# A change to a kernel

A Trainium2 kernel in raw Bass. Each change is traced through the code before it is run; then its result is given, and at the end why.

## The inputs

The reference program's inputs, by name, type and shape:

~~~text
x: float32 [4, 512, 512]
fside_BxS2xS2_0: float32 [4, 512, 512]
ctx_1024: float32 [4, 512, 256]
L0_attn_w_qa: float32 [512, 384]
L0_attn_q_norm_w: float32 [384]
L0_attn_w_qb: float32 [384, 3072]
L0_attn_w_kva: float32 [512, 192]
L0_attn_kv_norm_w: float32 [128]
L0_attn_w_kvb: float32 [128, 4096]
L0_attn_w_o: float32 [2048, 512]
L0_ffn_router_w: float32 [8, 512]
L0_ffn_w1: float32 [8, 512, 128]
L0_ffn_w2: float32 [8, 128, 512]
L0_ffn_w3: float32 [8, 512, 128]
~~~

## The kernel

This version passes the check below. Parts that the changes do not touch are left out, as marked.

~~~python
import concourse.bass as bass
from concourse import mybir
from contextlib import ExitStack
import math
B, L, D = 4, 512, 512
P = 128
TB = L // P
NT = B * TB
DC = D // P
H, DN, DR, DV = 16, 128, 64, 128
QL, KVL = 384, 128
QC = QL // P
AW = QL + KVL + DR
# ... lines 14 to 17 left out
PSCALE = 4096.0
ROUND = 12582912.0
QMAX = 127.0
def decoder_layer(nc, x, fside, ctxw, w_qa, q_norm_w, w_qb, w_kva, kv_norm_w, w_kvb, w_o,
                  router_w, w1, w2, w3, rope_tab, out):
    fp32, fp16, bf16, u32 = mybir.dt.float32, mybir.dt.float16, mybir.dt.bfloat16, mybir.dt.uint32
    ALU, ACT, AX = mybir.AluOpType, mybir.ActivationFunctionType, mybir.AxisListType
    RMAX = bass.bass_isa.ReduceOp.max
    es = ExitStack()
    def sem(name):
        return es.enter_context(nc.semaphore(name))
    def at(t, off, n):
        return t[:, off:off + n] if isinstance(off, int) else t[:, bass.ds(off, n)]
    x1_dram = nc.dram_tensor("x_after_attention", (B, L, D), fp32, kind="Internal").ap()
    with es:
        ident16 = es.enter_context(nc.sbuf_tensor("ident16", [P, P], fp16))
# ... lines 34 to 36 left out
        scal = es.enter_context(nc.sbuf_tensor("scal", [P, 40], fp32))
        banks = [es.enter_context(nc.psum_tensor(f"bank{i}", [P, 512], fp32)) for i in range(8)]
        half = scal[:, 0:4]
        phalf = scal[:, 4:8]
        amax = scal[:, 8:13]
        amx = scal[:, 13:18]
        ainv = scal[:, 18:23]
        uk = scal[:, 23:24]
        sc_exp = scal[:, 24:25]
        sc_y = scal[:, 25:26]
        sc_kr = scal[:, 26:27]
# ... lines 48 to 53 stand in the diff
        def take(cols, dt=fp32):
            words = cols if dt in (fp32, u32) else (cols + 1) // 2
            a = arena[:, place[0]:place[0] + words]
            place[0] += words
            assert place[0] <= ARENA, place
            return a if dt == fp32 else a.bitcast(dt)
        WA = take(2 * DC * AW, fp16)
        WQ = take(2 * QC * H * DN, fp16)
        WR = take(2 * QC * H * DR, fp16)
        early_free = place[0]
# ... lines 64 to 84 stand in the diff
        CF = take(QL + KVL)
        CH = take(2 * (QL + KVL), fp16)
        KF = take(2 * DR)
        KN = take(3 * P, fp16)
        st6 = take(6)
        mv = take(2)
        small = take(32)
        NEGM, NB, SUM, RC = (small[:, 2 * k:2 * k + 2] for k in range(4))
        R4 = small[:, 8:10]
        rstd = small[:, 10:11]
# ... lines 95 to 114 stand in the diff
        normed = sem("normed")
        amax_done, amax_all, units = sem("amax_done"), sem("amax_all"), sem("units")
        wa_hi, wa_lo = sem("wa_hi"), sem("wa_lo")
        hw_hi, hw_lo = sem("hw_hi"), sem("hw_lo")
        hw_t, hw_teb, hw_tek = sem("hw_t"), sem("hw_teb"), sem("hw_tek")
        hw_q, hw_o = sem("hw_q"), sem("hw_o")
        hw_qh, hw_ql, hw_oh, hw_ol = sem("hw_qh"), sem("hw_ql"), sem("hw_oh"), sem("hw_ol")
        dve_set = sem("dve_set")
        xt_in, ln_stat, ln_agg, ln_var, ln_rstd, xn_made, xn_hi, xn_lo = (
            sem(n) for n in ("xt_in", "ln_stat", "ln_agg", "ln_var", "ln_rstd", "xn_made", "xn_hi", "xn_lo"))
        xn_t, xn_te, qa_mm, kv_mm, sq_done, sv_made, srq_made = (
            sem(n) for n in ("xn_t", "xn_te", "qa_mm", "kv_mm", "sq_done", "sv_made", "srq_made"))
# ... lines 127 to 135 left out
        y_mm, y_added, xa_in, xa_out = sem("y_mm"), sem("y_added"), sem("xa_in"), sem("xa_out")
        TRI = ((0, 0), (0, 1), (1, 0))
# ... lines 138 to 165 stand in the diff
            return QN[:, (h * 2 + hl) * L + tok:(h * 2 + hl) * L + tok + n]
        def qr(par, kind, tok, n):
            return QR[:, (par * 3 + kind) * L + tok:(par * 3 + kind) * L + tok + n]
        def pt(hp, hl, kt, q, n):
            o = ((hp * 2 + hl) * TB + kt) * L + q
            return PT[:, o:o + n]
# ... lines 172 to 193 left out
        XALL = arena[:, XALL_AT:XALL_AT + NT * D]
        place[0] = 0
        WF = [take(TB * D) for _ in range(2)]
        WC = [take(TB * INNER) for _ in range(2)]
        W1S = take(E * D)
        assert place[0] <= early_free
        W3S = take(E * D)
        W1B, W3B, W2B = (take(E * D, bf16) for _ in range(3))
        moe = place[0]
# ... lines 203 to 211 stand in the diff
        QXT = [take(DC * L, bf16) for _ in range(2)]
        QWT = [take(DC * L, bf16) for _ in range(2)]
# ... lines 214 to 216 left out
        RT = take(DC * E)
# ... lines 218 to 221 left out
        XM, WM = [t[:, 48:52] for t in sm], [t[:, 52:56] for t in sm]
# ... lines 223 to 225 left out
        place[0] = moe
# ... lines 227 to 260 left out
        def later_sync(sp):
            def load_weights(u, l, b, after=None):
                w, s, done = ((fside, WF, wf_in), (ctxw, WC, wc_in))[l]
                if after is not None:
                    sp.wait_ge(w_q, after * TB + TB)
                    sp.wait_ge(done, 32)
                sp.dma_start(s[u].rearrange("p (t n) -> p t n", t=TB),
                             w[b].rearrange("(t p) n -> p t n", p=P)).then_inc(done, 16)
            sp.wait_ge(qn_mm, 2 * NPAIR)
# ... lines 270 to 275 left out
            sp.wait_ge(y_added, NPAIR)
# ... lines 277 to 320 left out
        def later_act(act):
# ... lines 322 to 327 left out
            def quantised(r, l, u, kind):
                wid, li = LIN[l][0], layer_of(r, l, u)
                c = wid // P
                made, rounded, tr, te, dst = ((x_q, qx_r, x_t, x_te, QXT), (w_q, qw_r, w_t, w_te, QWT))[kind]
                stride = wid if kind == 0 else D
                rows = (NX[u] if l == 0 else AG[u]) if kind == 0 else HF[u]
# ... lines 334 to 378 left out
        def later_dve(dve):
# ... lines 380 to 387 left out
            def norm_batch(r, u):
                s = r * 2 + u
                X = at(XALL, batch_of(r, u) * TB * D, TB * D)
# ... lines 391 to 433 left out
            def quantise(r, l, u, kind):
                wid, li = LIN[l][0], layer_of(r, l, u)
                vlink = chain(v_own, r * 8 + (l * 4 + kind * 2 + u), 5)
                src = (NX[u] if l == 0 else AG[u]) if kind == 0 else (WF[u] if l == 0 else WC[u])
                dst, sc, made = ((src, XM[u], x_q), (HF[u], WM[u], w_q))[kind]
# ... lines 439 to 460 left out
            def outputs(r, l, u):
# ... lines 462 to 471 left out
                if l == 1:
                    dve.wait_ge(l_out, li * TB + TB)
                    X = at(XALL, batch_of(r, u) * TB * D, TB * D)
# ... lines 475 to 556 left out
        def later_pe(pe):
            def channels(r, l, u):
                wid, li = LIN[l][0], layer_of(r, l, u)
                W, src = (WF[u], NX[u]) if l == 0 else (WC[u], AG[u])
# ... lines 561 to 673 left out
            hidden_t(NT - 1)
            down(NT - 1)
# ... lines 676 to 720 stand in the diff
                load_xt(4 * b + 4)
                load_xt(4 * b + 5)
                load_xt(4 * b + 6)
                store_xa(b - 1)
                load_xa(b)
                load_xt(4 * b + 7)
            store_xa(2)
            load_xa(3)
            later_sync(sp)
        @block.gpsimd
        def _(pool):
            pool.memset(half, -0.5).then_inc(const_made, 1)
            pool.memset(phalf, 0.5).then_inc(const_made, 1)
            pool.memset(eone, math.e).then_inc(const_made, 1)
# ... lines 735 to 748 stand in the diff
            def prep_norm(n):
                pool.wait_ge(sv_made, n + 1)
                pool.tensor_tensor(srq, sv, half[:, 0:2], ALU.pow).then_inc(srq_pow, 1)
            def bias(G, g):
                pool.wait_ge(s_max, G + 1)
                pool.tensor_tensor(NB[:, g % 2:g % 2 + 1], NEGM[:, g % 2:g % 2 + 1], sc_exp, ALU.mult)\
                    .then_inc(s_bias, 1)
            def rope_sum(i):
                pool.wait_ge(r_rot, i + 1)
                pool.tensor_tensor(RT1, RT1, RT2, ALU.add).then_inc(r_sum, 1)
# ... lines 759 to 764 left out
            def pair(i, j, first=False, last=False, prep=None):
                for g in range(8):
# ... lines 767 to 772 left out
                    if prep is not None and j == 0:
                        if g == 0:
# ... lines 775 to 788 stand in the diff
            later_pool(pool)
# ... lines 790 to 797 stand in the diff
                    act.wait_ge(hw_lo, h - 1)
                    act.wait_ge(hw_t, 2 * h - 2)
                B3 = SB.rearrange("p (c h n) -> p c h n", c=QC, h=H)
# ... lines 801 to 841 stand in the diff
                act.wait_ge(kv_mm, n + 1)
                act.activation(square_out[:, QL:QL + KVL], banks[Y_BANK][:, 0:KVL], ACT.Square,
                               accum_out=ssq[:, 1:2]).then_inc(sq_done, 1)
            def prep_scale(n):
                act.wait_ge(srq_made, n + 1)
                if not (isinstance(n, int) and n == 0):
                    act.wait_ge(ch_lo, n)
                act.activation(CF[:, 0:QL], banks[P_BANK][:, 0:QL], ACT.Copy, scale=srq[:, 0:1])
                act.activation(CF[:, QL:QL + KVL], banks[Y_BANK][:, 0:KVL], ACT.Copy,
                               scale=srq[:, 1:2]).then_inc(cf_made, 1)
            def prep_cn(n, par, tile):
                act.wait_ge(ch_lo, n + 1)
                act.activation(part_cn(par, tile), CH.rearrange("p (l c) -> p l c", l=2)[:, :, QL:QL + KVL],
                               ACT.Copy).then_inc(cn_made, 1)
# ... lines 856 to 864 left out
            def pt_evac(i, g):
# ... lines 866 to 869 left out
                hp = (g >> 2) & 1
                dst = PT[:, hp * 4096:(hp + 1) * 4096].rearrange("p (l k q) -> p l k q", l=2, k=TB)
                src = bank16[T_BANK].rearrange("p (l k q) -> p l k q", l=2, k=TB)
                act.activation(dst[:, :, 0:k + 1, k * P:(k + 1) * P], src[:, :, 0:k + 1, :],
                               ACT.Copy).then_inc(pt_te, 1)
            def out_hi(Hd, gpar, slot):
                act.wait_ge(pv_mm, Hd + 1)
                act.activation(ot(gpar, 0, slot, 0, L), banks[O_BANK][:, :], ACT.Copy).then_inc(o_hi, 1)
            def qn_hi_(Hd, h):
                act.wait_ge(qn_mm, Hd + 1)
                act.activation(qn(h, 0, 0, L), banks[Q_BANK][:, :], ACT.Copy).then_inc(qn_hi, 1)
            def rope_hi(i):
# ... lines 882 to 886 left out
                act.activation(v[:, :, 0, :], RT1.rearrange("p (a d) -> p a d", d=DR), ACT.Copy).then_inc(r_hi, 1)
            def pair(i, j, first=False, last=False, prep=None):
                G = 8 * i
                for g in range(8):
# ... lines 891 to 904 left out
                    if prep is not None and j == 0:
                        if g == 0:
                            prep_hi(prep[0])
                        if g == 2:
                            prep_te(prep[0])
# ... lines 910 to 914 left out
                        pt_evac(i, g - 2)
                    elif not first:
# ... lines 917 to 928 stand in the diff
            out_hi(2 * NPAIR - 2, 1, GH - 2)
            pt_evac(NPAIR - 1, 6)
# ... lines 931 to 934 left out
        def _(dve):
            n_set = [0]
            def own(ins):
# ... lines 938 to 1018 stand in the diff
                dve.wait_ge(ln_agg, n + 1)
# ... lines 1020 to 1026 stand in the diff
            def prep_var(n):
                dve.wait_ge(sq_done, n + 1)
                dve.tensor_scalar(sv[:, 0:1], ssq[:, 0:1], ua2[:, 0:1], 1e-6, ALU.mult, ALU.add)
                dve.tensor_scalar(sv[:, 1:2], ssq[:, 1:2], ua2[:, 1:2], 1e-6, ALU.mult, ALU.add).then_inc(sv_made, 1)
            def prep_srq(n):
                dve.wait_ge(srq_pow, n + 1)
                dve.tensor_scalar(srq, srq, amx[:, 0:1], None, ALU.mult).then_inc(srq_made, 1)
            def prep_rope(n, tile):
# ... lines 1035 to 1043 left out
                dve.tensor_tensor(KF[:, DR + 32:DR + 64], ps[:, KVL:KVL + 32], sin1, ALU.mult).then_inc(kr_own, 1)
            def prep_rope_sum(n):
# ... lines 1046 to 1048 left out
                dve.tensor_scalar(KF[:, DR:2 * DR], KF[:, 0:DR], sc_kr, None, ALU.mult).then_inc(kr_own, 1)
                dve.wait_ge(kr_own, 4 * n + 3)
                dve.tensor_copy(KN[:, 0:DR], KF[:, DR:2 * DR])
                dve.tensor_copy(KN[:, P:P + DR], KF[:, DR:2 * DR])
                dve.tensor_copy(KN[:, 2 * P + DR:3 * P], KF[:, DR:2 * DR]).then_inc(kr_own, 1)
                dve.wait_ge(kr_own, 4 * n + 4)
                dve.tensor_tensor(KN[:, DR:P], KF[:, DR:2 * DR], KN[:, 0:DR], ALU.subtract).then_inc(kr_made, 1)
            def prep_split(n):
                dve.wait_ge(cf_made, n + 1)
                if not (isinstance(n, int) and n == 0):
                    dve.wait_ge(ct_t, n)
                    dve.wait_ge(cn_made, n)
# ... lines 1061 to 1072 stand in the diff
                dve.wait_ge(s_mm, G + 1)
                dve.tensor_reduce(NEGM[:, g % 2:g % 2 + 1], banks[S_BANKS[g % 2]][:, 0:n], AX.X, ALU.max,
                                  negate=True).then_inc(s_max, 1)
            def normalise(G, g):
                n, k = ((g & 3) + 1) * P, g % 2
                dve.wait_ge(s_exp, G + 1)
                dve.reciprocal(RC[:, k:k + 1], SUM[:, k:k + 1]).then_inc(s_rc, 1)
                dve.wait_ge(s_rc, G + 1)
                dve.tensor_scalar(R4[:, k:k + 1], RC[:, k:k + 1], PSCALE, None, ALU.mult).then_inc(s_r4, 1)
# ... lines 1082 to 1088 left out
                dve.scalar_tensor_tensor(out=lo, in0=p, scalar=R4[:, k:k + 1], in1=hi, op0=ALU.mult,
                                         op1=ALU.subtract).then_inc(s_lo, 1)
            def out_lo(Hd, gpar, slot):
                dve.wait_ge(o_hi, Hd + 1)
                dve.tensor_tensor(ot(gpar, 1, slot, 0, L), banks[O_BANK][:, :], ot(gpar, 0, slot, 0, L),
                                  ALU.subtract).then_inc(o_lo, 1)
            def qn_lo_(Hd, h):
                dve.wait_ge(qn_hi, Hd + 1)
                dve.tensor_tensor(qn(h, 1, 0, L), banks[Q_BANK][:, :], qn(h, 0, 0, L), ALU.subtract).then_inc(qn_lo, 1)
# ... lines 1098 to 1108 left out
            def rope_out_hi(i, par):
                dve.wait_ge(r_th, i + 1)
                dve.tensor_copy(QR[:, par * 1536:par * 1536 + 1024], bank16[R_BANK]).then_inc(r_teh, 1)
            def rope_out_lo(i, par):
                dve.wait_ge(r_tl, i + 1)
                dve.tensor_copy(QR[:, par * 1536 + 1024:(par + 1) * 1536],
                                bank16[Q_BANK][:, 0:L]).then_inc(r_tel, 1)
            def add_y(q):
                dve.wait_ge(y_mm, q + 1)
                dve.wait_ge(xa_in, 16 * (q >> 3) + 16)
# ... lines 1119 to 1121 left out
            def pair(i, j, first=False, last=False, prep=None):
                G = 8 * i
                for g in range(8):
# ... lines 1125 to 1148 left out
                    if prep is not None and j == 0:
                        if g == 0:
                            prep_xn(prep[0])
                        if g == 1:
                            prep_lo(prep[0])
# ... lines 1154 to 1159 left out
                            prep_split(prep[0])
                    if prep is not None and j == 1 and g == 1:
# ... lines 1162 to 1177 stand in the diff
            qn_lo_(0, 0)
            walk(dve, pair)
# ... lines 1180 to 1182 left out
            for q in range(NPAIR - 5, NPAIR):
                add_y(q)
# ... lines 1185 to 1227 stand in the diff
                for lo, wid, bank, done in ((0, QL, P_BANK, qa_mm), (QL, KVL + DR, Y_BANK, kv_mm)):
                    k = 0
                    for c in range(DC):
                        for a, b in TRI:
                            w = (b * DC + c) * AW + lo
                            last = pe.matmul(banks[bank][:, 0:wid], XNT[:, (a * DC + c) * P:(a * DC + c + 1) * P],
# ... lines 1234 to 1243 stand in the diff
                    pe.wait_ge(r_teh, i + 1)
                for a in range(3):
                    last = pe.transpose(bank16[R_BANK][:, a * P:(a + 1) * P], KN[:, a * P:(a + 1) * P],
                                        ident16[:, :])
                last.then_inc(kr_t, 1)
# ... lines 1249 to 1270 left out
            def rope_t_lo(i):
# ... lines 1272 to 1276 left out
                bank = bank16[Q_BANK]
# ... lines 1278 to 1293 left out
            def scores(i, j, g):
                h, k, bp = g >> 2, g & 3, (i >> 3) & 1
                n, bank = (k + 1) * P, banks[S_BANKS[g % 2]]
# ... lines 1297 to 1310 left out
                pe.matmul(bank[:, q:n], identb[:, :], maskb[:, :], start=False, stop=True).then_inc(s_mm, 1)
# ... lines 1312 to 1347 left out
            def pair(i, j, first=False, last=False, prep=None):
                for g in range(8):
# ... lines 1350 to 1377 left out
                            project(i - back, heads, prep if j == 0 else None)
                    if g >= 2:
# ... lines 1380 to 1393 stand in the diff
            rope_t_lo(0)
            nope_mm(0, 0)
# ... lines 1396 to 1403 left out
def rope_table():
# ... lines 1405 to 1411 left out
    scale = 0.1 * math.log(factor) + 1.0
# ... lines 1413 to 1434 left out
~~~

## The check

Each version is built for the chip and then run in the instruction-level simulator with its race detector on. The run must end, and the outputs must be finite and agree with the reference within bounds. A version can fail by a data race, a semaphore race, a deadlock, NaN or inf, wrong values, a read of memory that it has not written, or a refusal by the build. The simulator fills memory that was never written with NaN and refuses most reads of bytes that still belong to an earlier tile. The race detector takes semaphore waits and drains, with what follows from them, as order. Queue order serves between TensorE's matmuls and transposes, except in the row-tile case below; on another engine it does not order a compute instruction's write after an earlier compute instruction's read, whatever the distance. It also counts as data races, when nothing orders them, two engines on one PSUM bank and 32-partition quadrant, reads included; two matmuls from different row tiles of one tiling mode into one bank and quadrant; and two Pool instructions in which different Q7 cores both read or both write the same 16 partitions, the cores being counted from each operand's start partition. A wait on an engine's compute instruction covers its earlier compute instructions. Most reads of SBUF or PSUM bytes last written under another tensor's name are refused, padding included.

## Change 1, to the kernel above

~~~diff
--- before.py
+++ after.py
@@ -48,6 +48,8 @@
         ua2 = scal[:, 27:29]
         eone = scal[:, 29:30]
         zerof = scal[:, 30:31]
+        qnw, knw = scal[:, 34:37], scal[:, 37:38]
+        amaxq = scal[:, 31:34]
         ARENA = 52200
         arena = es.enter_context(nc.sbuf_tensor("arena", [P, ARENA], fp32))
         place = [0]
@@ -64,21 +66,25 @@
         WO = take(2 * H * D, fp16)
         ROPE = take(2 * TB * 2 * DR)
         fixed = place[0]
-        CT = take(2 * 2 * (QC + 1) * L, fp16)
-        CN = take(2 * 2 * TB * KVL, fp16)
-        KR = take(2 * 3 * L, fp16)
         OT = take(2 * 2 * GH * L, fp16)
+        CT_N, CN_N, KR_N = 2 * (QC + 1) * L, 2 * TB * KVL, 3 * L
+        ODD_AT = 2 * place[0]
+        take(CT_N + CN_N + KR_N, fp16)
+        RT1, RT2 = take(TB * 2 * DR), take(TB * 2 * DR)
+        PF = take(2 * L)
+        PH = take(2 * 2 * L, fp16)
         XA_AT = place[0]
         XA = take(TB * D)
+        RH = take(TB * 2 * 2 * DR, fp16)
+        PT = take(2 * 2 * TB * L, fp16)
+        prepared = place[0]
+        EVEN_AT = 2 * place[0]
+        take(CT_N + CN_N + KR_N, fp16)
+        arena16 = arena[:, :].bitcast(fp16)
         XT = take(D)
         QN = take(2 * 2 * L, fp16)
         QR = take(2 * 3 * L, fp16)
-        RT1, RT2 = take(TB * 2 * DR), take(TB * 2 * DR)
-        RH = take(TB * 2 * 2 * DR, fp16)
         RL = take(TB * 2 * DR, fp16)
-        PF = take(2 * L)
-        PH = take(2 * 2 * L, fp16)
-        PT = take(2 * 2 * TB * L, fp16)
         XN = take(D)
         XH = take(2 * D, fp16)
         XNT = take(2 * D, fp16)
@@ -95,20 +101,20 @@
         ssq, sv, srq = small[:, 12:14], small[:, 14:16], small[:, 16:18]
         veps = small[:, 18:19]
         carry = small[:, 19:20]
-        square_out = take(QL + KVL)
-        end_attn = place[0]
+        square_out = take(QL + KVL, fp16)
+        SO = arena[:, early_free:early_free + H * D]
         place[0] = fixed
-        SA = take(DC * AW)
         SB = take(QC * H * (DN + DR))
         SK = take(H * (DN + DV))
-        SO = take(H * D)
-        qnw, knw = take(QC), take(1)
         HB = take(2 * 2 * QC * DN, fp16)
         HK = take(2 * 2 * 2 * P, fp16)
+        assert place[0] <= XA_AT
+        place[0] = XA_AT + TB * D
+        SA = take(DC * AW)
         HO = take(2 * 2 * D, fp16)
-        HBT = take(2 * QC * P, fp16)
-        HKT = take(2 * 2 * P, fp16)
-        place[0] = end_attn
+        HBT = take(2 * 2 * QC * P, fp16)
+        HKT = take(2 * 2 * 2 * P, fp16)
+        assert place[0] <= prepared
         const_made = sem("const_made")
         tab_in = sem("tab_in")
         wa_in, wb_in, wk_in, wo_in, nw_in = (sem(n) for n in ("wa_in", "wb_in", "wk_in", "wo_in", "nw_in"))
@@ -138,28 +144,31 @@
         S_BANKS, T_BANK, O_BANK, Y_BANK, Q_BANK, R_BANK, P_BANK = (0, 1), 2, 3, 4, 5, 6, 7
         bank16 = [b_[:, :].bitcast(fp16) for b_ in banks]
         bankb = [b_[:, :].bitcast(bf16) for b_ in banks]
-        def part(t, rows, par, tile):
-            v = t.rearrange("p (g a q) -> p g a q", g=2, a=rows)
+        def place_of(par):
             if isinstance(par, int):
-                return v[:, par, :, tile * P:(tile + 1) * P]
-            return v[:, bass.ds(par, 1), :, bass.ds(tile * P, P)].rearrange("p g a q -> p (g a) q")
+                return ODD_AT if par else EVEN_AT
+            return ((par + 1) & 1) * (EVEN_AT - ODD_AT) + ODD_AT
+        def rows_of(par, first, n, rows, tile):
+            v = at(arena16, place_of(par) + first, n).rearrange("p (a q) -> p a q", a=rows)
+            return v[:, :, tile * P:(tile + 1) * P] if isinstance(tile, int) else v[:, :, bass.ds(tile * P, P)]
+        def part_ct(par, tile):
+            return rows_of(par, 0, CT_N, 2 * (QC + 1), tile)
         def part_cn(par, tile):
-            v = CN.rearrange("p (g l t c) -> p g l t c", g=2, l=2, t=TB)
-            if isinstance(par, int):
-                return v[:, par, :, tile, :]
-            return v[:, bass.ds(par, 1), :, bass.ds(tile, 1), :].rearrange("p g l t c -> p (g l) (t c)")
+            return rows_of(par, CT_N, CN_N, 2, tile)
+        def part_kr(par, tile):
+            return rows_of(par, CT_N + CN_N, KR_N, 3, tile)
         def ct(par, hl, chunk, tok, n):
-            return at(CT, par * (2 * 4 * L) + (hl * 4 + chunk) * L + tok, n)
+            return at(arena16, place_of(par) + ((hl * 4 + chunk) * L + tok), n)
         def cn(par, hl, tile):
-            return at(CN, par * (2 * TB * P) + (hl * TB + tile) * P, P)
+            return at(arena16, place_of(par) + (CT_N + (hl * TB + tile) * P), P)
         def kr(par, kind, tok, n):
-            return at(KR, par * (3 * L) + kind * L + tok, n)
+            return at(arena16, place_of(par) + (CT_N + CN_N + kind * L + tok), n)
         def wq(hl, chunk, head):
             return at(WQ, (hl * QC + chunk) * H * DN + head * DN, DN)
         def wr(hl, chunk, pair):
             return at(WR, (hl * QC + chunk) * H * DR + pair * 2 * DR, 2 * DR)
         def wo(hl, head):
-            return at(WO, (hl * H + head) * D, D)
+            return at(WO, head * (2 * D) + hl * D, D)
         def ot(gpar, hl, head, tok, n):
             return at(OT, gpar * (2 * GH * L) + head * L + (hl * GH) * L + tok, n)
         def qn(h, hl, tok, n):
@@ -203,9 +212,9 @@
         NX = [take(TB * D) for _ in range(2)]
         HF = [take(TB * D) for _ in range(2)]
         WSB = [take(D) for _ in range(1)]
-        ones = take(P)
         assert place[0] <= XALL_AT
         place[0] = XALL_AT + NT * D
+        ones = take(P)
         SG = [take(TB * INNER) for _ in range(2)]
         AG = [take(TB * INNER) for _ in range(2)]
         QX = [take(TB * D, bf16) for _ in range(2)]
@@ -676,45 +685,35 @@
         block = es.enter_context(nc.Block())
         @block.sync
         def _(sp):
+            def load_xa(b):
+                src = x[b] if isinstance(b, int) else x[bass.ds(b, 1)].rearrange("a l n -> (a l) n")
+                sp.dma_start(XA.rearrange("p (t n) -> p t n", t=TB),
+                             src.rearrange("(t p) n -> p t n", p=P)).then_inc(xa_in, 16)
             sp.dma_start(SA.rearrange("p (c n) -> p c n", c=DC)[:, :, 0:QL],
                          w_qa.rearrange("(c p) n -> p c n", p=P)).then_inc(wa_in, 16)
             sp.dma_start(SA.rearrange("p (c n) -> p c n", c=DC)[:, :, QL:AW],
                          w_kva.rearrange("(c p) n -> p c n", p=P)).then_inc(wa_in, 16)
+            load_xa(0)
             sp.dma_start(qnw, q_norm_w.rearrange("(c p) -> p c", p=P), allow_slow_non_contiguous=True).then_inc(nw_in, 16)
             sp.dma_start(knw, kv_norm_w.rearrange("(c p) -> p c", p=P), allow_slow_non_contiguous=True).then_inc(nw_in, 16)
             sp.dma_start(SK, w_kvb).then_inc(wk_in, 16)
+            sp.dma_start(ROPE, rope_tab).then_inc(tab_in, 16)
             sp.dma_start(SB.rearrange("p (c n) -> p c n", c=QC),
                          w_qb.rearrange("(c p) n -> p c n", p=P)).then_inc(wb_in, 16)
             sp.dma_start(SO.rearrange("p (h n) -> p h n", h=H),
                          w_o.rearrange("(h p) n -> p h n", p=P)).then_inc(wo_in, 16)
-            sp.dma_start(ROPE, rope_tab).then_inc(tab_in, 16)
             def load_xt(n):
-                if isinstance(n, int) and n == 0:
-                    sp.wait_ge(hw_lo, H)
-                    sp.wait_ge(hw_hi, H)
-                    sp.wait_ge(hw_ql, H)
-                    sp.wait_ge(hw_ol, H)
-                    sp.wait_ge(wa_lo, 1)
-                    sp.wait_ge(hw_o, H)
-                else:
+                if not (isinstance(n, int) and n == TB):
                     sp.wait_ge(xn_made, n)
                 xf = x.rearrange("b l n -> (b l) n")
                 src = xf[n * P:(n + 1) * P, :] if isinstance(n, int) else xf[bass.ds(n * P, P), :]
                 sp.dma_start(XT, src).then_inc(xt_in, 16)
-            def load_xa(b):
-                src = x[b] if isinstance(b, int) else x[bass.ds(b, 1)].rearrange("a l n -> (a l) n")
-                sp.dma_start(XA.rearrange("p (t n) -> p t n", t=TB),
-                             src.rearrange("(t p) n -> p t n", p=P)).then_inc(xa_in, 16)
             def store_xa(b):
                 sp.wait_ge(y_added, 8 * b + 8)
                 dst = x1_dram[b] if isinstance(b, int) else x1_dram[bass.ds(b, 1)].rearrange("a l n -> (a l) n")
                 sp.dma_start(dst.rearrange("(t p) n -> p t n", p=P),
                              XA.rearrange("p (t n) -> p t n", t=TB)).then_inc(xa_out, 16)
                 sp.wait_ge(xa_out, 16 * b + 16)
-            load_xt(0)
-            load_xa(0)
-            with sp.Fori(1, TB) as n:
-                load_xt(n)
             for d in range(4):
                 load_xt(TB + d)
             with sp.Fori(1, 3) as b:
@@ -735,14 +734,13 @@
             for t, fill in ((ident16, 1.0), (identb, 1.0), (identf, 1.0)):
                 pool.memset(t[:, :], 0.0).then_inc(const_made, 1)
             pool.memset(maskb[:, :], 0.0).then_inc(const_made, 1)
-            pool.wait_ge(const_made, 7)
+            pool.memset(KN[:, P + DR:2 * P + DR], 0.0).then_inc(const_made, 1)
+            pool.wait_ge(const_made, 8)
             for t in (ident16, identb, identf):
                 pool.affine_select(out=t[:, :], in_=t[:, :], compare_op=ALU.not_equal, fill=1.0, base=0,
                                    pattern=[[-1, P]], channel_multiplier=1).then_inc(const_made, 1)
             pool.affine_select(out=maskb[:, :], in_=maskb[:, :], compare_op=ALU.is_ge, fill=-1e30, base=0,
                                pattern=[[-1, P]], channel_multiplier=1).then_inc(const_made, 1)
-            pool.wait_ge(amax_done, 1)
-            pool.partition_all_reduce(amx, amax, P, RMAX).then_inc(amax_all, 1)
             def prep_rstd(n):
                 pool.wait_ge(ln_var, n + 1)
                 pool.tensor_tensor(rstd, veps, half[:, 0:1], ALU.pow).then_inc(ln_rstd, 1)
@@ -775,14 +773,15 @@
                             prep_rstd(prep[0])
                         if g == 4:
                             prep_norm(prep[0])
-            pool.wait_ge(hw_lo, H)
-            pool.wait_ge(hw_o, H)
-            pool.wait_ge(hw_ql, H)
-            pool.wait_ge(hw_ol, H)
-            pool.memset(KN[:, P + DR:2 * P + DR], 0.0).then_inc(const_made, 1)
+            prep_rstd(0)
+            pool.wait_ge(amax_done, 1)
+            pool.partition_all_reduce(amx[:, 0:3], amax[:, 0:3], P, RMAX).then_inc(amax_all, 1)
             for n in range(TB):
-                prep_rstd(n)
+                if n + 1 < TB:
+                    prep_rstd(n + 1)
                 prep_norm(n)
+            pool.wait_ge(amax_done, 2)
+            pool.partition_all_reduce(amx[:, 3:5], amax[:, 3:5], P, RMAX).then_inc(amax_all, 1)
             rope_sum(0)
             rope_split(0)
             walk(pool, pair)
@@ -790,8 +789,6 @@
         @block.scalar
         def _(act):
             act.preload_act_table_set("exp_and_others")
-            act.wait_ge(units, 1)
-            act.activation(WA[:, 0:DC * AW], SA, ACT.Copy, scale=ainv[:, 0:1]).then_inc(wa_hi, 1)
             def split_head(h, hp):
                 if not (isinstance(h, int) and h < 2):
                     act.wait_ge(hw_o, h - 1)
@@ -801,41 +798,47 @@
                 src = B3[:, :, h:h + 1, :] if isinstance(h, int) else B3[:, :, bass.ds(h, 1), :]
                 src = src.rearrange("p c a n -> p c (a n)")
                 act.activation(HB[:, hp * 768:hp * 768 + 384].rearrange("p (c n) -> p c n", c=QC),
-                               src[:, :, 0:DN], ACT.Copy, scale=ainv[:, 1:2])
+                               src[:, :, 0:DN], ACT.Copy, scale=ainv[:, 3:4])
                 R3 = WR[:, 0:QC * H * DR].rearrange("p (c n) -> p c n", c=QC)
                 dst = R3[:, :, h * DR:(h + 1) * DR] if isinstance(h, int) else R3[:, :, bass.ds(h * DR, DR)]
-                act.activation(dst, src[:, :, DN:DN + DR], ACT.Copy, scale=ainv[:, 1:2])
+                act.activation(dst, src[:, :, DN:DN + DR], ACT.Copy, scale=ainv[:, 3:4])
                 for kv in range(2):
                     act.activation(HK[:, hp * 512 + kv * 256:hp * 512 + kv * 256 + P],
-                                   at(SK, h * 256 + kv * P, P), ACT.Copy, scale=ainv[:, 2 + kv:3 + kv])
+                                   at(SK, h * 256 + kv * P, P), ACT.Copy, scale=ainv[:, 1 + kv:2 + kv])
                 act.activation(HO[:, hp * 1024:hp * 1024 + D], at(SO, h * D, D), ACT.Copy,
                                scale=ainv[:, 4:5]).then_inc(hw_hi, 1)
-            def head_products(h):
+            def transposed(h, hp):
                 act.wait_ge(hw_t, 2 * h + 2)
-                act.activation(HKT, bank16[1][:, 0:512], ACT.Copy).then_inc(hw_tek, 1)
+                act.activation(HKT[:, hp * 512:(hp + 1) * 512], bank16[1 + 4 * hp][:, 0:512], ACT.Copy).then_inc(hw_tek, 1)
+            def head_products(h, hp):
                 act.wait_ge(hw_q, h + 1)
                 q3 = WQ[:, 0:QC * H * DN].rearrange("p (c n) -> p c n", c=QC)
-                act.activation(q3[:, :, bass.ds(h * DN, DN)], banks[2][:, 0:384].rearrange("p (c n) -> p c n", c=QC),
+                act.activation(q3[:, :, bass.ds(h * DN, DN)], banks[2 + 4 * hp][:, 0:384].rearrange("p (c n) -> p c n", c=QC),
                                ACT.Copy).then_inc(hw_qh, 1)
                 act.wait_ge(hw_o, h + 1)
-                act.activation(at(WO, h * D, D), banks[3][:, :], ACT.Copy).then_inc(hw_oh, 1)
-            split_head(0, 0)
-            split_head(1, 1)
-            with act.Fori(0, H // 2 - 1) as hh:
-                for hp in range(2):
-                    head_products(hh * 2 + hp)
-                    split_head(hh * 2 + hp + 2, hp)
-            with act.Fori(H // 2 - 1, H // 2) as hh:
-                for hp in range(2):
-                    head_products(hh * 2 + hp)
+                act.activation(wo(0, h), banks[3 + 4 * hp][:, :], ACT.Copy).then_inc(hw_oh, 1)
+            def all_heads():
+                act.wait_ge(units, 2)
+                split_head(0, 0)
+                split_head(1, 1)
+                transposed(0, 0)
+                with act.Fori(0, H // 2 - 1) as hh:
+                    for hp in range(2):
+                        transposed(hh * 2 + (hp + 1), 1 - hp)
+                        head_products(hh * 2 + hp, hp)
+                        split_head(hh * 2 + (hp + 2), hp)
+                with act.Fori(H // 2 - 1, H // 2) as hh:
+                    transposed(hh * 2 + 1, 1)
+                    head_products(hh * 2, 0)
+                    head_products(hh * 2 + 1, 1)
             def prep_hi(n):
                 act.wait_ge(xn_made, n + 1)
                 if not (isinstance(n, int) and n == 0):
                     act.wait_ge(xn_t, n)
                 act.activation(XH[:, 0:D], XN, ACT.Copy).then_inc(xn_hi, 1)
-            def prep_te(n):
+            def prep_te(n, bank=P_BANK):
                 act.wait_ge(xn_t, n + 1)
-                act.activation(XNT, bank16[P_BANK][:, :], ACT.Copy).then_inc(xn_te, 1)
+                act.activation(XNT, bank16[bank][:, :], ACT.Copy).then_inc(xn_te, 1)
             def prep_squares(n):
                 act.wait_ge(qa_mm, n + 1)
                 act.activation(square_out[:, 0:QL], banks[P_BANK][:, 0:QL], ACT.Square, accum_out=ssq[:, 0:1])
@@ -917,12 +920,24 @@
                         pt_evac(i - 1, g + 6)
                     if g == 3 and not last:
                         rope_hi(i + 1)
+            prep_hi(0)
+            act.wait_ge(units, 1)
+            act.activation(WA[:, 0:DC * AW], SA, ACT.Copy, scale=ainv[:, 0:1]).then_inc(wa_hi, 1)
+            prep_te(0, T_BANK)
             for n in range(TB):
-                prep_hi(n)
-                prep_te(n)
+                if n + 1 < TB:
+                    prep_hi(n + 1)
                 prep_squares(n)
+                if n + 1 < TB:
+                    prep_te(n + 1, T_BANK)
                 prep_scale(n)
                 prep_cn(n, 0, n)
+                if n >= 1:
+                    act.wait_ge(wb_in, 16)
+                    act.wait_ge(nw_in, 32)
+                    w = SB[:, (n - 1) * 3072:n * 3072]
+                    act.activation(w, w, ACT.Copy, scale=qnw[:, n - 1:n]).then_inc(normed, 1)
+            all_heads()
             rope_hi(0)
             qn_hi_(0, 0)
             walk(act, pair)
@@ -938,81 +953,80 @@
                 n_set[0] += 1
                 ins.then_inc(dve_set, 1)
                 dve.wait_ge(dve_set, n_set[0])
-            dve.wait_ge(wa_in, 32)
-            dve.tensor_reduce(amax[:, 0:1], SA, AX.X, ALU.max, apply_absolute_value=True)
-            dve.wait_ge(nw_in, 32)
-            dve.wait_ge(wk_in, 16)
-            own(dve.tensor_scalar(SK, SK, knw, None, ALU.mult))
-            k3 = SK.rearrange("p (h n) -> p h n", h=H)
-            dve.tensor_reduce(amax[:, 2:3], k3[:, :, 0:DN], AX.XY, ALU.max, apply_absolute_value=True)
-            dve.tensor_reduce(amax[:, 3:4], k3[:, :, DN:DN + DV], AX.XY, ALU.max, apply_absolute_value=True)
-            dve.wait_ge(wb_in, 16)
-            for c in range(QC):
-                w = SB[:, c * 3072:(c + 1) * 3072]
-                last = dve.tensor_scalar(w, w, qnw[:, c:c + 1], None, ALU.mult)
-            own(last)
-            dve.tensor_reduce(amax[:, 1:2], SB, AX.X, ALU.max, apply_absolute_value=True)
-            dve.wait_ge(wo_in, 16)
-            dve.tensor_reduce(amax[:, 4:5], SO, AX.X, ALU.max, apply_absolute_value=True).then_inc(amax_done, 1)
-            dve.wait_ge(amax_all, 1)
-            own(dve.tensor_scalar(amx, amx, 1e-30, None, ALU.max))
-            own(dve.reciprocal(ainv, amx))
-            own(dve.tensor_tensor(uk, amx[:, 0:1], amx[:, 2:3], ALU.max))
-            own(dve.reciprocal(ainv[:, 2:3], uk))
-            own(dve.tensor_scalar(sc_exp, uk, amx[:, 1:2], 1.0 / math.sqrt(DN + DR), ALU.mult, ALU.mult))
-            own(dve.tensor_scalar(sc_y, amx[:, 3:4], amx[:, 4:5], 1.0 / PSCALE, ALU.mult, ALU.mult))
-            own(dve.tensor_scalar(sc_kr, ainv[:, 2:3], amx[:, 0:1], None, ALU.mult))
-            own(dve.tensor_scalar(ua2[:, 0:1], amx[:, 0:1], amx[:, 0:1], 1.0 / QL, ALU.mult, ALU.mult))
-            dve.tensor_scalar(ua2[:, 1:2], amx[:, 0:1], amx[:, 0:1], 1.0 / KVL, ALU.mult, ALU.mult)\
-                .then_inc(units, 1)
-            dve.wait_ge(units, 1)
-            dve.wait_ge(wa_hi, 1)
-            dve.scalar_tensor_tensor(out=WA[:, DC * AW:2 * DC * AW], in0=SA, scalar=ainv[:, 0:1],
-                                     in1=WA[:, 0:DC * AW], op0=ALU.mult, op1=ALU.subtract).then_inc(wa_lo, 1)
+            def units_of_latents():
+                dve.wait_ge(amax_all, 1)
+                own(dve.tensor_scalar(amx[:, 0:3], amx[:, 0:3], 1e-30, None, ALU.max))
+                own(dve.reciprocal(ainv[:, 0:3], amx[:, 0:3]))
+                own(dve.tensor_tensor(uk, amx[:, 0:1], amx[:, 1:2], ALU.max))
+                own(dve.reciprocal(ainv[:, 1:2], uk))
+                own(dve.tensor_scalar(sc_kr, ainv[:, 1:2], amx[:, 0:1], None, ALU.mult))
+                own(dve.tensor_scalar(ua2[:, 0:1], amx[:, 0:1], amx[:, 0:1], 1.0 / QL, ALU.mult, ALU.mult))
+                dve.tensor_scalar(ua2[:, 1:2], amx[:, 0:1], amx[:, 0:1], 1.0 / KVL, ALU.mult, ALU.mult)\
+                    .then_inc(units, 1)
+                dve.wait_ge(units, 1)
+                dve.wait_ge(wa_hi, 1)
+                dve.scalar_tensor_tensor(out=WA[:, DC * AW:2 * DC * AW], in0=SA, scalar=ainv[:, 0:1],
+                                         in1=WA[:, 0:DC * AW], op0=ALU.mult, op1=ALU.subtract).then_inc(wa_lo, 1)
+            def units_of_heads():
+                dve.wait_ge(amax_all, 2)
+                own(dve.tensor_scalar(amx[:, 3:5], amx[:, 3:5], 1e-30, None, ALU.max))
+                own(dve.reciprocal(ainv[:, 3:5], amx[:, 3:5]))
+                own(dve.tensor_scalar(sc_exp, uk, amx[:, 3:4], 1.0 / math.sqrt(DN + DR), ALU.mult, ALU.mult))
+                dve.tensor_scalar(sc_y, amx[:, 2:3], amx[:, 4:5], 1.0 / PSCALE, ALU.mult, ALU.mult).then_inc(units, 1)
             def split_head(h, hp):
                 dve.wait_ge(hw_hi, h + 1)
                 B3 = SB.rearrange("p (c h n) -> p c h n", c=QC, h=H)
                 src = B3[:, :, h:h + 1, :] if isinstance(h, int) else B3[:, :, bass.ds(h, 1), :]
                 src = src.rearrange("p c a n -> p c (a n)")
                 b2 = HB[:, hp * 768:(hp + 1) * 768].rearrange("p (l c n) -> p l c n", l=2, c=QC)
-                dve.scalar_tensor_tensor(out=b2[:, 1], in0=src[:, :, 0:DN], scalar=ainv[:, 1:2],
+                dve.scalar_tensor_tensor(out=b2[:, 1], in0=src[:, :, 0:DN], scalar=ainv[:, 3:4],
                                          in1=b2[:, 0], op0=ALU.mult, op1=ALU.subtract)
                 def r3(hl):
                     w = WR[:, hl * QC * H * DR:(hl + 1) * QC * H * DR].rearrange("p (c n) -> p c n", c=QC)
                     return w[:, :, h * DR:(h + 1) * DR] if isinstance(h, int) else w[:, :, bass.ds(h * DR, DR)]
-                dve.scalar_tensor_tensor(out=r3(1), in0=src[:, :, DN:DN + DR], scalar=ainv[:, 1:2],
+                dve.scalar_tensor_tensor(out=r3(1), in0=src[:, :, DN:DN + DR], scalar=ainv[:, 3:4],
                                          in1=r3(0), op0=ALU.mult, op1=ALU.subtract)
                 for kv in range(2):
                     o = hp * 512 + kv * 256
                     dve.scalar_tensor_tensor(out=HK[:, o + P:o + 2 * P], in0=at(SK, h * 256 + kv * P, P),
-                                             scalar=ainv[:, 2 + kv:3 + kv], in1=HK[:, o:o + P],
+                                             scalar=ainv[:, 1 + kv:2 + kv], in1=HK[:, o:o + P],
                                              op0=ALU.mult, op1=ALU.subtract)
                 o = hp * 1024
                 dve.scalar_tensor_tensor(out=HO[:, o + D:o + 2 * D], in0=at(SO, h * D, D), scalar=ainv[:, 4:5],
                                          in1=HO[:, o:o + D], op0=ALU.mult, op1=ALU.subtract).then_inc(hw_lo, 1)
-            def head_products(h):
+            def transposed(h, hp):
                 dve.wait_ge(hw_t, 2 * h + 1)
-                dve.tensor_copy(HBT, bank16[0][:, 0:768]).then_inc(hw_teb, 1)
+                dve.tensor_copy(HBT[:, hp * 768:(hp + 1) * 768], bank16[4 * hp][:, 0:768]).then_inc(hw_teb, 1)
+            def head_products(h, hp):
                 dve.wait_ge(hw_qh, h + 1)
                 q3 = WQ[:, 0:QC * H * DN].rearrange("p (c n) -> p c n", c=QC)
                 q3l = WQ[:, QC * H * DN:].rearrange("p (c n) -> p c n", c=QC)
-                dve.tensor_tensor(q3l[:, :, bass.ds(h * DN, DN)], banks[2][:, 0:384].rearrange("p (c n) -> p c n", c=QC),
+                dve.tensor_tensor(q3l[:, :, bass.ds(h * DN, DN)], banks[2 + 4 * hp][:, 0:384].rearrange("p (c n) -> p c n", c=QC),
                                   q3[:, :, bass.ds(h * DN, DN)], ALU.subtract).then_inc(hw_ql, 1)
                 dve.wait_ge(hw_oh, h + 1)
-                dve.tensor_tensor(at(WO, (H + h) * D, D), banks[3][:, :], at(WO, h * D, D),
-                                  ALU.subtract).then_inc(hw_ol, 1)
-            split_head(0, 0)
-            split_head(1, 1)
-            with dve.Fori(0, H // 2 - 1) as hh:
-                for hp in range(2):
-                    head_products(hh * 2 + hp)
-                    split_head(hh * 2 + hp + 2, hp)
-            with dve.Fori(H // 2 - 1, H // 2) as hh:
-                for hp in range(2):
-                    head_products(hh * 2 + hp)
+                dve.tensor_tensor(wo(1, h), banks[3 + 4 * hp][:, :], wo(0, h), ALU.subtract).then_inc(hw_ol, 1)
+            def all_heads():
+                units_of_heads()
+                split_head(0, 0)
+                split_head(1, 1)
+                transposed(0, 0)
+                with dve.Fori(0, H // 2 - 1) as hh:
+                    for hp in range(2):
+                        transposed(hh * 2 + (hp + 1), 1 - hp)
+                        head_products(hh * 2 + hp, hp)
+                        split_head(hh * 2 + (hp + 2), hp)
+                with dve.Fori(H // 2 - 1, H // 2) as hh:
+                    transposed(hh * 2 + 1, 1)
+                    head_products(hh * 2, 0)
+                    head_products(hh * 2 + 1, 1)
             def prep_ln(n):
-                dve.wait_ge(xt_in, 16 * n + 16)
-                dve.bn_stats(st6, XT).then_inc(ln_stat, 1)
+                if isinstance(n, int) and n < TB:
+                    dve.wait_ge(xa_in, 16)
+                    src = XA[:, n * D:(n + 1) * D]
+                else:
+                    dve.wait_ge(xt_in, 16 * (n - TB) + 16)
+                    src = XT
+                dve.bn_stats(st6, src).then_inc(ln_stat, 1)
                 dve.wait_ge(ln_stat, n + 1)
                 dve.memset(carry, 0.0)
                 dve.bn_aggr(mv, st6).then_inc(ln_agg, 1)
@@ -1020,7 +1034,8 @@
                 dve.tensor_scalar(veps, mv[:, 1:2], 1e-5, None, ALU.add).then_inc(ln_var, 1)
             def prep_xn(n):
                 dve.wait_ge(ln_rstd, n + 1)
-                dve.tensor_scalar(XN, XT, mv[:, 0:1], rstd, ALU.subtract, ALU.mult).then_inc(xn_made, 1)
+                src = XA[:, n * D:(n + 1) * D] if isinstance(n, int) and n < TB else XT
+                dve.tensor_scalar(XN, src, mv[:, 0:1], rstd, ALU.subtract, ALU.mult).then_inc(xn_made, 1)
             def prep_lo(n):
                 dve.wait_ge(xn_hi, n + 1)
                 dve.tensor_tensor(XH[:, D:2 * D], XN, XH[:, 0:D], ALU.subtract).then_inc(xn_lo, 1)
@@ -1061,12 +1076,12 @@
                 dve.tensor_copy(CH[:, 0:512], CF).then_inc(ch_hi, 1)
                 dve.wait_ge(ch_hi, n + 1)
                 dve.tensor_tensor(CH[:, 512:1024], CF, CH[:, 0:512], ALU.subtract).then_inc(ch_lo, 1)
-            def prep_out(n, par, tile):
+            def prep_out(n, par, tile, bank=P_BANK):
                 dve.wait_ge(ct_t, n + 1)
-                dve.tensor_copy(part(CT, 8, par, tile), bank16[P_BANK].rearrange("p (a q) -> p a q", a=8))\
+                dve.tensor_copy(part_ct(par, tile), bank16[bank].rearrange("p (a q) -> p a q", a=8))\
                     .then_inc(ct_te, 1)
                 dve.wait_ge(kr_t, n + 1)
-                dve.tensor_copy(part(KR, 3, par, tile), bank16[R_BANK][:, 0:3 * P].rearrange("p (a q) -> p a q", a=3))\
+                dve.tensor_copy(part_kr(par, tile), bank16[R_BANK][:, 0:3 * P].rearrange("p (a q) -> p a q", a=3))\
                     .then_inc(kr_te, 1)
             def row_max(G, g):
                 n = ((g & 3) + 1) * P
@@ -1162,16 +1177,42 @@
                         prep_out(*prep)
                     if (j, g) in ADD and started(i - ADD[j, g]):
                         add_y(i - ADD[j, g])
+            def largest(dst, src):
+                return dve.tensor_reduce(dst, src, AX.X, ALU.max, apply_absolute_value=True)
+            dve.wait_ge(wa_in, 32)
+            largest(amax[:, 0:1], SA)
+            prep_ln(0)
+            prep_xn(0)
+            prep_lo(0)
+            dve.wait_ge(nw_in, 32)
+            dve.wait_ge(wk_in, 16)
+            own(dve.tensor_scalar(SK, SK, knw, None, ALU.mult))
+            k3 = SK.rearrange("p (h n) -> p h n", h=H)
+            dve.tensor_reduce(amax[:, 1:2], k3[:, :, 0:DN], AX.XY, ALU.max, apply_absolute_value=True)
+            dve.tensor_reduce(amax[:, 2:3], k3[:, :, DN:DN + DV], AX.XY, ALU.max, apply_absolute_value=True)\
+                .then_inc(amax_done, 1)
+            units_of_latents()
+            dve.wait_ge(tab_in, 16)
             for n in range(TB):
-                prep_ln(n)
-                prep_xn(n)
-                prep_lo(n)
+                if n + 1 < TB:
+                    prep_ln(n + 1)
+                    prep_xn(n + 1)
+                    prep_lo(n + 1)
                 prep_var(n)
                 prep_rope(n, n)
                 prep_srq(n)
                 prep_rope_sum(n)
                 prep_split(n)
-                prep_out(n, 0, n)
+                prep_out(n, 0, n, O_BANK)
+                if n >= 2:
+                    dve.wait_ge(normed, n - 1)
+                    largest(amaxq[:, n - 2:n - 1], SB[:, (n - 2) * 3072:(n - 1) * 3072])
+            dve.wait_ge(normed, QC)
+            own(largest(amaxq[:, 2:3], SB[:, 2 * 3072:3 * 3072]))
+            dve.tensor_reduce(amax[:, 3:4], amaxq, AX.X, ALU.max)
+            dve.wait_ge(wo_in, 16)
+            largest(amax[:, 4:5], SO).then_inc(amax_done, 1)
+            all_heads()
             rotate(0)
             rope_out_hi(0, 0)
             rope_out_lo(0, 0)
@@ -1185,43 +1226,53 @@
             later_dve(dve)
         @block.tensor
         def _(pe):
-            pe.wait_ge(const_made, 11)
-            def head_weights(h, hp):
+            pe.wait_ge(const_made, 12)
+            def transpose_head(h, hp):
                 pe.wait_ge(hw_lo, h + 1)
-                if not (isinstance(h, int) and h == 0):
-                    pe.wait_ge(hw_teb, h)
-                    pe.wait_ge(hw_tek, h)
+                if not (isinstance(h, int) and h < 2):
+                    pe.wait_ge(hw_teb, h - 1)
+                    pe.wait_ge(hw_tek, h - 1)
                 for a in range(6):
-                    last = pe.transpose(bank16[0][:, a * P:(a + 1) * P],
+                    last = pe.transpose(bank16[4 * hp][:, a * P:(a + 1) * P],
                                         HB[:, hp * 768 + a * P:hp * 768 + (a + 1) * P], ident16[:, :])
                 last.then_inc(hw_t, 1)
                 for a in range(4):
-                    last = pe.transpose(bank16[1][:, a * P:(a + 1) * P],
+                    last = pe.transpose(bank16[1 + 4 * hp][:, a * P:(a + 1) * P],
                                         HK[:, hp * 512 + a * P:hp * 512 + (a + 1) * P], ident16[:, :])
                 last.then_inc(hw_t, 1)
+            def multiply_head(h, hp):
                 pe.wait_ge(hw_teb, h + 1)
                 pe.wait_ge(hw_tek, h + 1)
-                if not (isinstance(h, int) and h == 0):
-                    pe.wait_ge(hw_ql, h)
-                    pe.wait_ge(hw_ol, h)
+                if not (isinstance(h, int) and h < 2):
+                    pe.wait_ge(hw_ql, h - 1)
+                    pe.wait_ge(hw_ol, h - 1)
+                bt, kt = HBT[:, hp * 768:(hp + 1) * 768], HKT[:, hp * 512:(hp + 1) * 512]
                 for r in range(QC):
                     for n, (a, b) in enumerate(TRI):
-                        last = pe.matmul(banks[2][:, r * P:(r + 1) * P], HBT[:, (a * QC + r) * P:(a * QC + r + 1) * P],
-                                         HKT[:, b * P:(b + 1) * P], start=(n == 0), stop=(n == 2))
+                        last = pe.matmul(banks[2 + 4 * hp][:, r * P:(r + 1) * P], bt[:, (a * QC + r) * P:(a * QC + r + 1) * P],
+                                         kt[:, b * P:(b + 1) * P], start=(n == 0), stop=(n == 2))
                 last.then_inc(hw_q, 1)
                 for n, (a, b) in enumerate(TRI):
-                    last = pe.matmul(banks[3][:, :], HKT[:, (2 + a) * P:(3 + a) * P],
+                    last = pe.matmul(banks[3 + 4 * hp][:, :], kt[:, (2 + a) * P:(3 + a) * P],
                                      HO[:, (hp * 2 + b) * D:(hp * 2 + b + 1) * D], start=(n == 0), stop=(n == 2))
                 last.then_inc(hw_o, 1)
-            for h in range(2):
-                head_weights(h, h)
-            with pe.Fori(1, H // 2) as hh:
-                for hp in range(2):
-                    head_weights(hh * 2 + hp, hp)
-            def prep_t(n):
+            def all_heads():
+                transpose_head(0, 0)
+                for h in range(2):
+                    transpose_head(h + 1, 1 - h)
+                    multiply_head(h, h)
+                with pe.Fori(1, H // 2 - 1) as hh:
+                    for hp in range(2):
+                        transpose_head(hh * 2 + (hp + 1), 1 - hp)
+                        multiply_head(hh * 2 + hp, hp)
+                with pe.Fori(H // 2 - 1, H // 2) as hh:
+                    transpose_head(hh * 2 + 1, 1)
+                    multiply_head(hh * 2, 0)
+                    multiply_head(hh * 2 + 1, 1)
+            def prep_t(n, bank=P_BANK):
                 pe.wait_ge(xn_lo, n + 1)
                 for a in range(8):
-                    last = pe.transpose(bank16[P_BANK][:, a * P:(a + 1) * P], XH[:, a * P:(a + 1) * P], ident16[:, :])
+                    last = pe.transpose(bank16[bank][:, a * P:(a + 1) * P], XH[:, a * P:(a + 1) * P], ident16[:, :])
                 last.then_inc(xn_t, 1)
             def prep_mm(n):
                 pe.wait_ge(xn_te, n + 1)
@@ -1234,10 +1285,10 @@
                                              WA[:, w:w + wid], start=(k == 0), stop=(k == 3 * DC - 1))
                             k += 1
                     last.then_inc(done, 1)
-            def prep_t2(n, i=None):
+            def prep_t2(n, i=None, bank=P_BANK):
                 pe.wait_ge(ch_lo, n + 1)
                 for a in range(8):
-                    last = pe.transpose(bank16[P_BANK][:, a * P:(a + 1) * P], CH[:, a * P:(a + 1) * P], ident16[:, :])
+                    last = pe.transpose(bank16[bank][:, a * P:(a + 1) * P], CH[:, a * P:(a + 1) * P], ident16[:, :])
                 last.then_inc(ct_t, 1)
                 pe.wait_ge(kr_made, n + 1)
                 if i is not None:
@@ -1380,14 +1431,21 @@
                         probs_t(i, g - 2)
                     elif not first:
                         probs_t(i - 1, g + 6)
+            prep_t(0, T_BANK)
+            pe.wait_ge(wa_lo, 1)
+            prep_mm(0)
             for n in range(TB):
+                if n + 1 < TB:
+                    prep_t(n + 1, T_BANK)
                 if n:
                     pe.wait_ge(ct_te, n)
-                prep_t(n)
-                if n:
                     pe.wait_ge(kr_te, n)
-                prep_mm(n)
-                prep_t2(n)
+                prep_t2(n, None, O_BANK)
+                if n + 1 < TB:
+                    prep_mm(n + 1)
+            all_heads()
+            pe.wait_ge(hw_ql, H)
+            pe.wait_ge(hw_ol, H)
             pe.wait_ge(kr_te, TB)
             rope_mm(0)
             rope_t_hi(0)
~~~

### Trace

1. Hunks in order.
- scal: qnw, knw and amaxq at columns 31 to 37.
- Arena: CT/CN/KR become one block per parity (ODD_AT, EVEN_AT); OT, RT1, RH, PT move.
- square_out becomes fp16; SO lies at early_free; staging is re-laid and HBT/HKT doubled.
- part_ct, part_cn, part_kr, ct, cn, kr, wo are rewritten.
- ones moves past XALL.
- sync: load_xa(0) is early, load_xt starts at tile 4, six waits are gone.
- gpsimd: KN memset early, two all-reduces.
- scalar, vector, tensor: the first four preps are pipelined with banks T and O, then all_heads runs on banks 0 to 7.

2. Does the arena fit? In words:
- WA 2304, WQ 6144, WR 3072 give early_free 11520. WO 8192 and ROPE 1024 give fixed 20736.
- OT depends on GH, whose line is left out. GH = 8 gives 8192, so 28928 is ODD_AT/2. The block is 3328: 32256. RT1+RT2 1024, PF 1024, PH 1024: XA_AT 35328.
- XA: 37376. RH 512, PT 4096: prepared 41984. Even block: 45312.
- XT 512, QN 1024, QR 1536, RL 256, XN/XH/XNT 1536, CF 512, CH 512, KF 128, KN 192, small parts 40, square_out 256: 51816, under 52200.
- Staging: SB 9216, SK 4096, HB 768, HK 512 end at 35328, equal to XA_AT. SA 2304, HO 1024, HBT 768, HKT 512 from 37376 end at 41984, equal to prepared.

Both asserts hold by equality. scal columns reach 38 of 40.

3. Is SO over WO safe? `SO = arena[:, early_free:early_free + H * D]` is 8192 words, exactly WO. `wo` puts head h at fp16 h*1024, which is SO's words of head h and no other. ACT writes wo(0,h) after `hw_o` h+1, which follows PE's `hw_lo` h+1, hence DVE's and ACT's reads of SO head h. `largest(amax[:, 4:5], SO)` precedes units 2. Closed for h = 0, 7 and 15 alike.

4. Do the prologue preps write into staging? `prep_out(n, 0, n, O_BANK)` uses parity 0, so EVEN_AT, beyond prepared. The dynamic form gives (0+1)&1 = 1, EVEN, and 0 for odd. part_cn has 2 rows of 512 with a 128 slice, matching CH's source. XT, XN and KN lie above 45312 and XA lies between the two staging blocks, so the removed load_xt waits are not missed.

5. Loads. xa_in 16 gates prep_ln for n < 4. load_xt(4) waits for nothing, and XT has no earlier reader. load_xt(5) waits for xn_made 5, after prep_xn(4) read XT. The wait value is 16*(n-4)+16, so tile 4 needs 16. No two xt_in transfers are in flight together.

6. Constants: 3 + 3 + 1 + KN = 8, then 4 selects = 12; PE waits for 12. The memset covers KN columns 192 to 319, and DVE writes the others.

7. Can the prologue hang? PE order: t0, mm0, t1, t2(0), mm1, t(2), t2(1), mm2, and so on.
- DVE prep_lo(0) needs xn_hi 1 from ACT's first instruction. Pool gives rstd(0) before it waits for amax_done 1. units 1 releases WA hi, then wa_lo, then PE.
- DVE in n=0 does ln/xn/lo(1): Pool's prep_rstd(1) comes before prep_norm(0), and ACT's prep_hi(1) before prep_squares(0). PE t(1) gets xn_lo 2, and ACT prep_te(1) gets xn_t 2. prep_scale(0), prep_split(0) and t2(0) follow.
- n=1 repeats. In n=3 the n+1 parts are skipped on every engine. normed reaches 1, 2, 3 at the ends of ACT trips 1, 2, 3; DVE asks for 1 in trip 2 and 2 in trip 3, then 3. No cycle.

8. Single buffers with a tile of lookahead. Does prep_xn(1) overwrite XN that prep_lo(0) still reads on DVE? DVE queue order would not serve, but `dve.wait_ge(ln_stat, n + 1)` at 2 waits on a later DVE instruction and covers it. ACT's read is covered by xn_hi 1, and mv by the same ln_stat wait. rstd: Pool waits for ln_var 2, after prep_xn(0). XH: prep_hi(1) waits for xn_t 1, prep_lo(1) for xn_hi 2. XNT: prep_te(1) follows kv_mm 1. sv: DVE waited for srq_pow. srq: Pool's sv_made 2 follows sq_done 2, after prep_scale(0). ssq: squares(1) follows srq_made 1.

9. Prologue PSUM. Bank 2: t(1) follows mm0's xn_te 1. Banks 7 and 4: mm1 follows t2(0), whose ch_lo 1 follows cf_made 1 and DVE's rope reads. ACT and DVE on bank 4: prep_rope follows sq_done, prep_scale follows srq_made. Banks 3 and 6: ct_te n and kr_te n precede t2(n). The Trainium skill names bank × quadrant as the guarded unit, and these waits are by bank.

10. Entry to the heads. SB is scaled in place by ACT and then read by ACT; the wait `units` 2 follows DVE's normed 3, so it is ordered. amaxq's three columns are finished by own() before they are reduced. units_of_heads uses uk and amx[:, 2:3], waited earlier. The second all-reduce writes only columns 3 and 4. Every ainv index follows the renumbering: K 1, V 2, Q 3, O 4.

11. Heads by hand. PE: T0 T1 M0 T2 M1; then hh=1..6 gives T3 M2 … T14 M13; last T15 M14 M15. T2 needs hw_lo 3, from split_head(2) after head_products(0), which needs M0, already issued. ACT and DVE copy T1 before head_products(0).
- Slots: T2 rewrites banks 0/1 after teb 1 and tek 1. M2 rewrites banks 2/3 after ql 1 and ol 1. Copying T2 into HBT/HKT slot 0 follows hw_t 5/6, after M0. split_head(2) waits for hw_o 1, hw_lo 1, hw_t 2, freeing HB, HK, HO slot 0.
- Reads of banks 2/3 and 6/7 go ACT then DVE through hw_qh and hw_oh.
- T1 into banks 4/5 follows hw_lo 2, past the prep readers; M0 and M1 in banks 2, 3, 6, 7 come later still.

No cycle at 15: hw_lo 16 comes from trip hh=6.

12. Into attention. PE waits for hw_ql 16, hw_ol 16, kr_te 4 before rope_mm on bank 6. RT1 lies over SK: DVE's wait on hw_qh 16 follows PE's hw_lo 16, covering all split reads. PF, PH and PT lie in part over HB, HK, HO, HBT and HKT, whose PE readers precede the first scores.

13. square_out fp16: sums of 512 products of unit-scale inputs with weights at most 1 give squares far below 65504 for ordinary data, and the accumulator output is fp32. Legal by the printed lines.

14. MoE overlays. W3S on may lie on WO/OT; `sp.wait_ge(y_added, NPAIR)` and DVE's last add_y order what is seen. XALL_AT, the writer of ones and the router load are left out, as is any further use of end_attn; nothing is guessed about them.

15. No printed line leaves a fault. The riskiest new access is WO written over SO, closed by `act.wait_ge(hw_o, h + 1)`; next is the XN lookahead, closed by the ln_stat wait. The forecast is a pass, with the unseen overlay lines as the remaining doubt.

Verdict before the run: it passes the check (chance of passing: 77 in 100).

### Result

The version passed the check.

## Why change 1 passed

A near version failed with a data race:

~~~text
PsumBankConflict: PSUM bank conflict (core 0): Activation READ(bank6) and the earlier PE WRITE(bank6) both use PSUM bank 6, partitions 0-31, and nothing orders them: the earlier instruction is PE instruction #540 and engine Activation is only synchronized with PE instructions through #521.
Prior Instruction I-6083 :  PE Matmult out=[dt.float32@bank6_set+128:[[512, 128], [1, 128]]] in=[dt.float16@arena_set+18944:[[104400, 128], [1, 128]], dt.float16@arena_set+85120:[[104400, 128], [1, 128]]] start_tensor_calc=False stop_tensor_calc=False tile_size=(128, 128) tile_position=(0, 0) 
[cut]
~~~

From that version to this one:

~~~diff
--- before.py
+++ after.py
@@ -1445,4 +1445,6 @@
                     prep_mm(n + 1)
             all_heads()
+            pe.wait_ge(hw_ql, H)
+            pe.wait_ge(hw_ol, H)
             pe.wait_ge(kr_te, TB)
             rope_mm(0)
~~~

The weakest place is the handover from the heads to attention. Slot 1 heads put their product in `banks[2 + 4 * hp]`, which is bank 6, and `R_BANK` is also 6. Head 15 is the last there. ACT copies it after `hw_q` 16, then DVE subtracts after `hw_qh` 16 and increments `hw_ql`.

On PE, `multiply_head(15, 1)` asks for `hw_ql` and `hw_ol` 14 only, and `kr_te` 4 belongs to the finished prologue. `pe.wait_ge(hw_ql, H)` supplies the missing order: 16 implies DVE's read and, through `hw_qh`, ACT's. `pe.wait_ge(hw_ol, H)` likewise implies DVE's and ACT's reads of bank 7.

The near version lacks exactly these two lines. Its message has a PE write to bank 6 at column 128. The operand at 18944 is `WR` (16896) plus 2048. The one at 85120 is the even block (83968) plus 1152, chunk 2 at token 128. That is `rope_mm(0)`, although its body is left out. ACT's instruction is cut; likely it is head 15's copy.

The rule, two engines on one bank and quadrant unordered, is in the check and in the skill's PSUM page, which reports wrong data on trn2. Before the change, heads used banks 0 to 3 only, and the prologue came between.

The trace in hindsight. Step 12 decided it: "PE waits for hw_ql 16, hw_ol 16, kr_te 4 before rope_mm on bank 6", with step 11's ACT-then-DVE order on bank 6. The final step nevertheless ranked SO and XN as riskier.

Step 7 has one slip: "xn_hi 1 from ACT's first instruction". `act.preload_act_table_set("exp_and_others")` stands before it; the order argued is unaffected.

Step 2 took GH = 8 from a left-out line. The message's address 85120 fits the even block at 83968, which supports that value. Step 13 rested on "ordinary data", and step 14 on left-out overlay lines. The pass settles the second for this run's inputs, in the simulator. The recounted arena total is 51816 of 52200.

To carry over. When a setup phase is moved next to the main phase and spreads over more PSUM banks, check for each bank the main phase writes first that PE waits for the setup's last readers, since in-loop waits lag by the buffer depth.
